# Audio tower: DCT embedding, gated phase attention and a routed expert layer

A Trainium2 kernel in Tile, and a series of changes to it. Each change is traced through the code, then its result is given.

The kernel handles 64 sequences as 16 groups of four, each group's tokens being cut into four full tiles and a tail tile. The tensor engine embeds folded frames through DCT tables, then computes values, gates and outputs, mostly as seven block products over `token_sums` operands that accumulate in shared PSUM tiles. The vector, scalar and GpSimd engines do the folding, normalisation, Tanh and Sin work between the products. The loop is pipelined: while group g runs its gate and attention, group g + 1 is embedded and group g - 1 goes through its experts and is stored to `out`. Tiles come from tagged pools with a fixed number of slots, and semaphores derived from each tile's reads and writes order the engines and the DMA queues.

## The inputs

The reference program's inputs, by name, type and shape:

~~~text
x: float32 [64, 80000]
L0_attn_Wk: float32 [512, 32]
L0_attn_bk: float32 [32]
L0_attn_Wq: float32 [512, 32]
L0_attn_bq: float32 [32]
L0_attn_Wv: float32 [512, 512]
L0_attn_bv: float32 [512]
L0_attn_set_weights: float32 [4]
L0_attn_pos_freqs: float32 [8]
L0_attn_Wg: float32 [512, 512]
L0_attn_bg: float32 [512]
L0_attn_pos_weight: float32 [1]
L0_attn_Wo: float32 [512, 512]
L0_attn_bo: float32 [512]
L0_ffn_Wg: float32 [512, 16]
L0_ffn_bg: float32 [16]
L0_ffn_We: float32 [16, 512, 512]
L0_ffn_be: float32 [16, 512]
~~~

## The kernel

This version passes the check below. Parts that the changes do not touch are left out, as marked.

~~~python
import math
from contextlib import ExitStack
from itertools import chain
import numpy as np
import concourse.bacc as bacc
import concourse.bass as bass
import concourse.tile as tile
from concourse import mybir
from concourse._compat import with_exitstack
from concourse.bass_utils import run_bass_kernel_spmd
from concourse.masks import make_identity
F32 = mybir.dt.float32
I32 = mybir.dt.int32
AF = mybir.ActivationFunctionType
ALU = mybir.AluOpType
AX = mybir.AxisListType
B, L, D = 64, 157, 512
T_IN = 80000
P = 128
C = D // P
H = D // 2
GB = 4
NG = B // GB
LP = 160
Q = P // GB
NM = LP // Q
TAIL = NM - 1
SLOT = [0, 1, 3, 4, 2]
HT = P // 2
HN = HT + 2 * P
LT = L - Q * TAIL
BLOCK = [1, 2, 3, 0, 4]
SETS, PLANES = 4, 8
F = SETS * PLANES
E = 16
EPS = 1e-5
PI = math.pi
ROUND = 1.5 * 2.0**23
SEES = [(0, 4 * Q), (Q, 4 * Q), (2 * Q, 4 * Q), (0, LP), (2 * Q, 3 * Q)]
START = [sum(hi - lo for lo, hi in SEES[:n]) for n in range(NM)]
NS = sum(hi - lo for lo, hi in SEES)
ORDER = [TAIL, *range(TAIL)]
@with_exitstack
def audio_tower(ctx: ExitStack, tc: tile.TileContext, a, out):
    nc = tc.nc
    ctx.enter_context(tc.manual_schedule())
    pool = lambda name, bufs, **kw: ctx.enter_context(tc.tile_pool(name=name, bufs=bufs, **kw))
# ... lines 48 to 53 left out
    def load(name, shape, src=None):
        t = const.tile(shape, F32, name=name, tag=name)
        nc.sync.dma_start(out=t, in_=a[name] if src is None else src)
        return t
    def psum():
        return ps_mm.tile([P, 2, 512], F32, tag="mm", name="mm")
    def bank():
        return psum()[:, 0, :]
    S = [{} for _ in range(NG)]
    sub = lambda *x: nc.vector.tensor_tensor(*x, ALU.subtract)
    add = lambda *x: nc.vector.tensor_tensor(*x, ALU.add)
    def half(x, m):
        return x[:, :, HN * m : HN * (m + 1)]
    def tile_of(x, n):
        return x[..., P * SLOT[n] : P * (SLOT[n] + 1)]
    def load_half(g, m):
        if g < NG:
            if m == 0:
                S[g]["xT"] = p1.tile([P, C, 2 * HN], F32, tag="xT", name="xT", bufs=2)
            nc.sync.dma_start(out=half(S[g]["xT"], m), in_=a["frames"][g, m])
    def fold_once(g, m, engine=nc.gpsimd):
        if g < NG:
            ft = half(S[g]["xT"], m)
            even = p2.tile([P, 2, HN], F32, tag="even", name="even")
            add(even, ft[:, :2], ft[:, 2:])
            engine.tensor_tensor(ft[:, :2], ft[:, :2], ft[:, 2:], ALU.subtract)
            S[g]["even", m] = even
    def fold_twice(g, m):
        if g < NG:
            ft, even = half(S[g]["xT"], m), S[g].pop(("even", m))
            add(ft[:, 2], even[:, 0], even[:, 1])
            sub(ft[:, 3], even[:, 0], even[:, 1])
            for n in range(2):
                to, by = ft[:, n], ft[:, 1 - n]
                nc.vector.scalar_tensor_tensor(to, by, lift[:, n : n + 1], to, ALU.mult, ALU.add)
    def load_raw(name, n, parts=(slice(None),)):
        t = p1.tile([P, C, n], F32, tag="we", name=name, bufs=GB)
        for of in parts:
            nc.sync.dma_start(out=t[:, of], in_=a[name][:, of])
        return t
    tables = p1.tile([P, 6 + C, P], F32, tag="we", name="tables", bufs=GB)
    nc.sync.dma_start(out=tables[:, :2], in_=a["tables"][:, :2])
    raw_kq = load_raw("wkq", 2 * F)
    nc.sync.dma_start(out=tables[:, 2:6], in_=a["tables"][:, 2:])
    raw_v = load_raw("wv", D, (slice(1, 2), slice(3, 4), slice(0, C, 2)))
    load_half(0, 0)
    nc.sync.dma_start(out=tables[:, 6:], in_=a["table_sums"].partition_broadcast(P))
    dct_e = load("dct_e", [P, 2, P])
    trig_o = load("trig_o", [P, 2, P + 1])
    lift = load("lift", [P, 2])
    load_half(0, 1)
    bv = load("bv", [P, D], a["bv"].partition_broadcast(P))
    raw_g = load_raw("wg", D)
    freqs = load("freqs", [2 * PLANES, 1])
    ptrig = load("ptrig", [2 * PLANES, 3])
    pos = p2.tile([2 * PLANES, LP], F32, tag="u", name="pos")
    nc.sync.dma_start(out=pos, in_=a["pos"])
    posw = load("posw", [P, 1], a["posw"].partition_broadcast(P))
    setw = load("setw", [2 * F, SETS], a["setw"].partition_broadcast(2 * F))
    setsel = load("setsel", [2 * F, SETS])
    hbg = load("hbg", [P, C], a["bg"])
    bkq = load("bkq", [P, 1])
    bo = load("bo", [P, D], a["bo"].partition_broadcast(P))
    hmask = load("hmask", [P, NS])
    load_half(1, 0)
# ... lines 119 to 121 left out
    quad = load("quad", [P, GB, E])
    rbg = load("rbg", [P, GB, E], a["rbg"].partition_broadcast(P))
    revexp = load("revexp", [P, GB, E])
    rowbase = load("rowbase", [P, 3])
    wv = const.tile([P, C, D], F32, name="wv", tag="wv")
    wg = const.tile([P, C, D], F32, name="wg", tag="wg")
    wkq = const.tile([P, C, 2 * F], F32, name="wkq", tag="wkq")
    ident = const.tile([P, P], F32, name="ident", tag="ident")
    make_identity(nc, ident)
    mean = const.tile([P, P], F32, name="mean", tag="mean")
    nc.gpsimd.memset(mean, 1.0 / D)
    power = const.tile([P, NM], F32, name="power", tag="power")
    nc.gpsimd.memset(power, -0.5)
    quarter = const.tile([P, 1], F32, name="quarter", tag="quarter")
    nc.gpsimd.memset(quarter, PI / 2)
    def warm(n):
        ps = bank()
        for _ in range(n):
            nc.tensor.matmul(ps[:, :P], ident, ident, start=True, stop=True)
    PARTS = (((0, 1), (1, 3)), ((2, 1), (3, 3)), ((4, 0),), ((5, 2),))
    def through_dct(raw, k, to, start=True, stop=True, of=(0, 1)):
        last = len(PARTS[k]) - 1
        for i, (table, r) in enumerate(PARTS[k]):
            if i in of:
                nc.tensor.matmul(
                    to,
                    tables[:, table],
                    raw[:, r],
                    start=start and i == 0,
                    stop=stop and i == last,
                    skip_group_check=not stop,
                )
    def add_up(raw, n, tag, engine=nc.vector):
        total = p1.tile([P, 2, n], F32, tag=tag, name="total")
        engine.tensor_tensor(total, raw[:, :2], raw[:, 2:], ALU.add)
        engine.tensor_tensor(total[:, 0], total[:, 0], total[:, 1], ALU.add)
        return total[:, 0]
    def less_mean(total, k, to):
        nc.tensor.matmul(to, tables[:, 6 + k], total, start=False, stop=True, skip_group_check=True)
    def means(total, ps):
        nc.tensor.matmul(ps, mean, total, start=True, stop=True)
    def centre(raw, ps, n):
        sub(raw, raw, ps.unsqueeze(1).to_broadcast([P, C, n]))
    def moments(mv, h):
        st = small.tile([P, 6], F32, tag="st", name="st", bufs=4)
        nc.vector.bn_stats(st, h)
        nc.vector.bn_aggr(mv, st)
    def deviation(rstd, var):
        nc.gpsimd.tensor_scalar(rstd, var, EPS, None, ALU.add)
        nc.gpsimd.tensor_tensor(rstd, rstd, power[:, : rstd.shape[-1]], ALU.pow)
    def shifts(mean, rstd):
        shift = small.tile([P, NM], F32, tag="shift", name="shift")[:, : rstd.shape[-1]]
        nc.gpsimd.tensor_tensor(shift, mean, rstd, ALU.mult)
        nc.gpsimd.tensor_scalar(shift, shift, -1.0, None, ALU.mult)
        return shift
    def by_tokens(ps, x, n, w):
        for c in range(C):
            nc.tensor.matmul(ps, tile_of(x[:, c], n), w[:, c, :], start=(c == 0), stop=(c == C - 1))
        return ps
    deviations = [const.tile([P, Q], F32, name=f"dev{k}", tag=f"dev{k}") for k in range(2)]
    for x in deviations:
        nc.gpsimd.memset(x, 0.0)
    def embed(g, n):
        s = S[g]
        if n == 0:
            s["res"] = {}
            s["res2"] = []
        h = psum()
        h, odd = h[:, 0, :], h[:, 1, :].rearrange("p (n j) -> p n j", n=2)
        by_r = h.rearrange("p (j r) -> p r j", r=4)
        ft = tile_of(s["xT"], n)
        for i in range(2):
            nc.tensor.matmul(by_r[:, 2 * i, :], ft[:, 2 + i], dct_e[:, i, :], start=True, stop=True)
        for i in range(2):
            nc.tensor.matmul(odd[:, i, : P + 1], ft[:, i], trig_o[:, i, :], start=True, stop=True)
        s["h", n] = h, odd
    def residual(g, n):
        s = S[g]
        if n == TAIL:
            return p1.tile([P, D], F32, tag="res_t", name="res_t", bufs=3)
        if n % 2 == 0:
            s["res2"].append(p1.tile([P, 2, D], F32, tag="res", name="res", bufs=6))
        return s["res2"][-1][:, n % 2, :]
    def embed_statistics(g, n):
        s = S[g]
        if n == 0:
            s["mv"] = small.tile([P, NM, 2], F32, tag="mv", name="mv", bufs=2)
        h, odd = s.pop(("h", n))
        s["res"][n] = r = residual(g, n)
        of_r, to_r = (x.rearrange("p (j r) -> p r j", r=4) for x in (h, r))
        sines = p2.tile([P, P + 1], F32, tag="sines", name="sines")
        nc.scalar.copy(sines, odd[:, 1, : P + 1])
        nc.scalar.copy(to_r[:, 0::2, :], of_r[:, 0::2, :])
        add(to_r[:, 1, :], odd[:, 0, :P], sines[:, :P])
        sub(to_r[:, 3, :], odd[:, 0, 1 : P + 1], sines[:, 1 : P + 1])
        moments(s["mv"][:, SLOT[n], :], r)
    def embed_deviation(g, n):
        s = S[g]
        k = slice(SLOT[n], SLOT[n] + 1)
        s["rstd", n] = rstd = deviations[g % 2][:, k]
        deviation(rstd, s["mv"][:, k, 1])
    def embed_deviations(g, of=range(NM), known=False):
        s = S[g]
        lo, hi = min(SLOT[n] for n in of), max(SLOT[n] for n in of) + 1
        rstd, mv = deviations[g % 2][:, lo:hi], s["mv"][:, lo:hi]
        if not known:
            deviation(rstd, mv[:, :, 1])
        shift = shifts(mv[:, :, 0], rstd)
        more = small.tile([P, NM], F32, tag="more", name="more", bufs=6)[:, : hi - lo]
        nc.gpsimd.tensor_scalar(more, rstd, 1.0, None, ALU.add)
        for n in of:
            k = slice(SLOT[n] - lo, SLOT[n] - lo + 1)
            s["rstd", n] = rstd[:, k]
            s["st", n] = shift[:, k], more[:, k]
    def embed_res(g, n):
        s = S[g]
        shift, more = s.pop(("st", n))
        nc.scalar.activation(s["res"][n], s["res"][n], AF.Identity, bias=shift, scale=more)
    def add_bo(g, n):
        r = S[g]["res"][n]
        nc.gpsimd.tensor_tensor(r, r, bo, ALU.add)
    def keep_deviations(g):
        turned = p2.tile([P, Q], F32, tag="turned", name="turned")
        nc.vector.transpose(turned, deviations[g % 2])
        S[g]["row"] = row = dram.tile([NM, GB, Q], F32, tag="row", name="row")
        for i in range(GB):
            nc.sync.dma_start(out=row[:, i], in_=turned[Q * i : Q * i + NM])
    def spread_deviations(g):
        s = S[g]
        s["scale"] = scale = p2.tile([P, 2, HN], F32, tag="even", name="scale")
        row = s.pop("row").rearrange("s b t -> (s b t)")
        nc.sync.dma_start(out=scale.rearrange("p m t -> p (m t)"), in_=row.partition_broadcast(P))
    def scale_all(g):
        s = S[g]
        if g == 0:
            scale = psum()
            lo = 0
            for n in (0, 1, TAIL, TAIL, 2, 3):
                rows = slice(0, P) if n != TAIL else slice(0, HT) if lo < HN - 1 else slice(HT, P)
                m, at = divmod(lo, HN)
                w = rows.stop - rows.start
                nc.tensor.transpose(
                    scale[:, m, at : at + w], s["rstd", n][rows].to_broadcast([w, P]), ident[rows, rows]
                )
                lo += w
        else:
            scale = s.pop("scale")
        for m in range(2):
            x = half(s["xT"], m)
            nc.vector.tensor_tensor(x, x, scale[:, m, :HN].unsqueeze(1).to_broadcast([P, C, HN]), ALU.mult)
    def quarters(w):
        return [[w[:, 2 * k : 2 * k + 2, n * H : (n + 1) * H] for n in range(2)] for k in range(2)]
    def weight_sums(w, t, engine=nc.vector):
        (b11, b12), (b21, b22) = quarters(w)
        less = lambda *x: engine.tensor_tensor(*x, ALU.subtract)
# ... lines 277 to 284 left out
    def factors(w, t):
        (b11, b12), (b21, b22) = quarters(w)
        return {1: b11, 2: b21, 3: b22, 4: t[3], 5: t[0], 6: t[1], 7: t[2]}
    def halves(x):
        return [[half(x, m)[:, 2 * k : 2 * k + 2] for k in range(2)] for m in range(2)]
    def alike(first, second):
        n = 2 * P
        yield first[:, :, :n], second[:, :, -n:]
        if first.shape[2] > n:
            yield first[:, :, n:], second[:, :, :-n]
    def token_sums(g, tail=True, engine=nc.vector):
        n = HN if tail else 2 * P
        blocks = S[g]["blocks"]
        (a11, a12), (a21, a22) = [[y[:, :, :n] for y in blocks[0]], [y[:, :, -n:] for y in blocks[1]]]
        S[g]["sums"] = made = {}
        def new(i):
            made[i] = p1.tile([P, 2, HN], F32, tag=f"sum{i}", name="sum")[:, :, :n]
            return made[i]
        for (to, x), (_, y) in zip(alike(new(0), a21), alike(made[0], a22)):
            engine.tensor_tensor(to, x, y, ALU.add)
        yield
        for (x, y), (_, to) in zip(alike(a11, a21), alike(a11, new(2))):
            engine.tensor_tensor(to, x, y, ALU.subtract)
        yield
        sub(new(1), made[0], a11)
        yield
        sub(new(3), a12, made[1])
        yield
    def operand(g, i):
        (a11, a12), (a21, a22) = S[g]["blocks"]
        return {1: a11, 2: a12, 4: a22}[i] if i in (1, 2, 4) else S[g]["sums"][{3: 3, 5: 0, 6: 1, 7: 2}[i]]
    ONTO = {2: 1, 4: 7, 3: 5}
    def room(g, i):
        held = S[g].setdefault("held", {})
        first = i not in ONTO
        ps = psum() if first else held.pop(ONTO[i])
        if i in ONTO.values():
            held[i] = ps
        return ps, first
    def product(g, i, fac):
        ps, first = room(g, i)
        ps = ps[:, :, :H]
        x, w = operand(g, i), fac[i]
        lhs = x[:, :, -2 * P :] if i in (4, 7) else x[:, :, : 2 * P]
        for b in range(2):
            for c in range(2):
                nc.tensor.matmul(
                    ps[:, b, :],
                    lhs[:, c, P * b : P * (b + 1)],
                    w[:, c, :],
                    start=(first and c == 0),
                    stop=(c == 1),
                    skip_group_check=not first,
                )
        return ps
# ... lines 340 to 353 left out
    def value_buffer(g, n):
        s = S[g]
        if n == TAIL:
            s["v", n] = p1.tile([P, D], F32, tag="v_t", name="v_t")
        else:
            s["v2", n // 2] = v = p1.tile([P, 2, D], F32, tag="v", name="v", bufs=2)
            for b in range(2):
                s["v", n + b] = v[:, b, :]
    def value(g, n):
        s = S[g]
        s["vps", n] = by_tokens(psum()[:, 0, :], s["xT"], n, wv)
    def keep_value(g, n):
        s = S[g]
        if n % 2 == 0:
            value_buffer(g, n)
        ps = s.pop(("vps", n))
        if g == 0:
            nc.vector.scalar_tensor_tensor(s["v", n], ps, s["rstd", n], bv, ALU.mult, ALU.add)
        else:
            add(s["v", n], ps, bv)
    def value_product(g, i):
        S[g]["ps"] = i, product(g, i, fac_v)
    def keep_product(g):
        s = S[g]
        i, ps = s.pop("ps")
        if i == 1:
            value_buffer(g, 0)
            value_buffer(g, 2)
        gather(i, ps, [[s["v2", m][:, :, n : n + H] for n in (0, H)] for m in range(2)])
    def add_bv(g, m, of=slice(0, D)):
        v = S[g]["v2", m][:, :, of]
        by = bv[:, of].unsqueeze(1).to_broadcast([P, 2, of.stop - of.start])
        nc.gpsimd.tensor_tensor(v, v, by, ALU.add)
    sigp = const.tile([P, 1], F32, name="sigp", tag="sigp")
    sigp2 = const.tile([P, 1], F32, name="sigp2", tag="sigp2")
    wvec = const.tile([2 * F, 1], F32, name="wvec", tag="wvec")
    pf = const.tile([2 * PLANES, NM, Q], F32, name="pf", tag="pf")
    kf = const.tile([P, NM, GB, Q], F32, name="kf", tag="kf")
    qf = const.tile([P, NM, GB, Q], F32, name="qf", tag="qf")
    att = const.tile([P, 2, NS], F32, name="att", tag="att")
    share = const.tile([P, NS], F32, name="share", tag="share")
    def constants():
        nc.vector.tensor_scalar(hbg, hbg, 0.5, None, ALU.mult)
        sw = lambda name, n: small.tile([2 * F, n], F32, tag=name, name=name, bufs=1)
# ... lines 398 to 402 left out
        turns = p2.tile([2 * PLANES, LP], F32, tag="even", name="turns")
        nc.vector.tensor_scalar(turns, pos, freqs, None, ALU.mult)
        for _ in range(2):
            whole = p2.tile([2 * PLANES, LP], F32, tag="be", name="whole", bufs=1)
            nc.vector.tensor_scalar(whole, turns, ROUND, ROUND, ALU.add, ALU.subtract)
            rest = p2.tile([2 * PLANES, LP], F32, tag="even", name="rest")
            nc.vector.tensor_tensor(rest, turns, whole, ALU.subtract)
            turns = rest
        folded = p2.tile([2 * PLANES, LP], F32, tag="be", name="folded", bufs=1)
# ... lines 412 to 437 left out
    all_v = t_v = const.tile([P, 4, 2, H], F32, name="t_v", tag="t_v")
    t_o = const.tile([P, 4, 2, H], F32, name="t_o", tag="t_o")
    t_g = const.tile([P, 3, 2, H], F32, name="t_g", tag="t_g")
# ... lines 441 to 443 left out
    def by_halves(ps):
        return ps[:, :, :HN]
    def project(g):
        s = S[g]
        ps = psum()[:, 0, :]
        for c in range(C):
            for k in range(2):
                nc.tensor.matmul(
                    ps[2 * F * k : 2 * F * (k + 1), :HN],
                    wkq[:, c, :],
                    half(s["xT"], k)[:, c],
                    start=(c == 0),
                    stop=(c == C - 1),
                )
        s["u"] = u = p2.tile([P, 2, HN], F32, tag="even", name="u")
        nc.scalar.activation(u[:, 0], ps[:, :HN], AF.Tanh, bias=bkq)
    def fold_phases(g):
        u = S[g]["u"]
        nc.vector.scalar_tensor_tensor(u[:, 1], u[:, 0], -1.0, u[:, 0], ALU.mult, ALU.max)
    def phasors(g, of=(0, 1)):
        u = S[g]["u"]
        for n, to in ((0, kf), (1, qf)):
            if n not in of:
                continue
            for k in range(2):
                rows = slice(2 * F * k + F * n, 2 * F * k + F * (n + 1))
                to_k = to.rearrange("p s b t -> p (s b t)")[:, HN * k : HN * (k + 1)]
                nc.scalar.activation(to_k[F : 2 * F], u[rows, 0], AF.Sin, scale=PI)
                nc.scalar.activation(to_k[:F], u[rows, 1], AF.Sin, bias=quarter[rows], scale=-PI)
    def weigh():
        nc.vector.tensor_scalar(qf[: 2 * F], qf[: 2 * F], wvec, None, ALU.mult)
    def gate_part(g, o):
        s = S[g]
        if o == 0:
            s["gT"] = p1.tile([P, C, 2 * HN], F32, tag="gT", name="gT")
        ps = psum()
        for k in range(2):
            for c in range(C):
                nc.tensor.matmul(
                    ps[:, k, :HN],
                    wg[:, c, o * P : (o + 1) * P],
                    half(s["xT"], k)[:, c],
                    start=(c == 0),
                    stop=(c == C - 1),
                )
        to = s["gT"][:, o].rearrange("p (m t) -> p m t", m=2)
        nc.scalar.activation(to, by_halves(ps), AF.Tanh, bias=hbg[:, o : o + 1], scale=0.5)
    def gate_product(g, i):
        s = S[g]
        if i == 1:
            s["gT"] = p1.tile([P, C, 2 * HN], F32, tag="gT", name="gT")
        (ps, first), rhs, w = room(g, i), operand(g, i), fac_g[i]
        for o in range(2):
            for c in range(2):
                nc.tensor.matmul(
                    ps[:, o, :HN],
                    w[:, c, o * P : (o + 1) * P],
                    rhs[:, c],
                    start=(first and c == 0),
                    stop=(c == 1),
                    skip_group_check=not first,
                )
        part = halves(s["gT"])
        if i != 2:
            gather(i, by_halves(ps), part)
        for k, m, n in ((2, 0, 0), (5, 1, 1), (3, 0, 1), (4, 1, 0)):
            if k == i:
                for o in range(2):
                    to = part[m][n][:, o]
                    c = 2 * n + o
                    of = ps[:, o, :HN] if i == 2 else to
                    nc.scalar.activation(to, of, AF.Tanh, bias=hbg[:, c : c + 1], scale=0.5)
    def scores(g):
        ps = bank()
        for n in range(NM):
            lo, hi = SEES[n]
            for i in range(GB):
                to = ps[Q * i : Q * (i + 1), START[n] : START[n] + hi - lo]
                nc.tensor.matmul(to, kf[:, SLOT[n], i], qf[:, lo // Q : hi // Q, i], start=True, stop=True)
        nc.vector.tensor_tensor(att[:, 0], ps[:, :NS], hmask, ALU.mult)
        nc.vector.tensor_tensor(att[:, 1], att[:, 0], share, ALU.add)
    def read(g, c):
        s = S[g]
        parts = [psum(), psum()]
        banks = [ps[:, b, : 2 * LP] for ps in parts for b in range(2)]
        for n in (3, 0, 1, 2, TAIL):
            for i in range(GB):
                q = slice(Q * i, Q * (i + 1))
                lo, hi = SEES[n]
                to = banks[i].rearrange("p (s t) -> p s t", s=2)[:, :, lo:hi]
                by = att[q, :, START[n] : START[n] + hi - lo]
                nc.tensor.matmul(
                    to, s["v", n][q, c * P : (c + 1) * P], by, start=(n == 3), stop=(n == TAIL)
                )
        for k, ps in enumerate(parts):
            of = slice(2 * k, 2 * k + 2)
            r = ps[:, :, : 2 * LP].rearrange("p b (s n t) -> p b s n t", s=2, n=NM)
            th = s["gT"][:, c].rearrange("p (n b t) -> p b n t", n=NM, b=GB)[:, of]
            for n, op in enumerate((ALU.mult, ALU.add)):
                nc.vector.tensor_tensor(th, r[:, :, n], th, op)
    def output_product(g, i):
        s = S[g]
        ps = product(g, i, fac_o)
        (r11, r12), (r21, r22) = ([r[:, :, n : n + H] for n in (0, H)] for r in s["res2"])
        last = g + 1 == NG
        more = lambda to, x: (nc.vector if last or g == 0 else nc.gpsimd).tensor_tensor(to, to, x, ALU.add)
        if i == 1:
            s["u"] = [p2.tile([P, 2, H], F32, tag="u", name="u") for _ in range(2)]
            nc.scalar.copy(s["u"][0], ps)
        first, second = s["u"]
        if i == 2:
            add(r11, ps, r11)
            if last:
                add_bias(g - 1, ORDER[0])
        elif i == 6:
            add(first, ps, first)
            more(r12, first)
            more(r21, first)
        elif i == 7:
            add(second, ps, first)
            more(r22, second)
        elif i == 5:
            add(r22, ps, r22)
        elif i == 3:
            add(r12, ps, r12)
        elif i == 4:
            add(r21, ps, r21)
            for of in ((2,), (3,)) if last else ((2, 3),):
                statistics2(g, of)
    def output_tail(g):
        s = S[g]
        r = s["res"][TAIL]
        add(r, by_tokens(psum()[:, 0, :], s["gT"], TAIL, wo), r)
    def statistics2(g, of):
        s = S[g]
        mv = small.tile([P, 2, 2], F32, tag="mv2", name="mv2", bufs=3)[:, : len(of)]
        for k, n in enumerate(of):
            moments(mv[:, k, :], s["res"][n])
        rstd = small.tile([P, 2], F32, tag="rstd", name="rstd", bufs=5)[:, : len(of)]
        deviation(rstd, mv[:, :, 1])
        shift = mv[:, :, 0] if at_end(g, of[0]) else shifts(mv[:, :, 0], rstd)
        for k, n in enumerate(of):
            s["st2", n] = rstd[:, k : k + 1], shift[:, k : k + 1]
    def at_end(g, n):
        return g + 1 == NG and n in (3, 0, 1)
    def normal2(g, n):
        s = S[g]
        if n == TAIL:
            x = p1.tile([P, D], F32, tag="v_t", name="x2_t")
        else:
            if n % 2 == 0:
                s["x22"] = p1.tile([P, 2, D], F32, tag="v", name="x2", bufs=2)
            x = s["x22"][:, n % 2, :]
        rstd, shift = s.pop(("st2", n))
        if at_end(g, n):
            nc.vector.tensor_scalar(x, s["res"][n], shift, rstd, ALU.subtract, ALU.mult)
        else:
            nc.scalar.activation(x, s["res"][n], AF.Identity, bias=shift, scale=rstd)
        s["x2", n] = x
    def turn_blocks(g, n):
        s = S[g]
        if n == TAIL:
            s["blocks2"] = p1.tile([P, C * GB, LP], F32, tag="gT", name="turned2")
        to = s["blocks2"].rearrange("p (q c) t -> p c q t", c=C)[..., Q * n : Q * (n + 1)]
        nc.vector.transpose(to, s.pop(("x2", n)).rearrange("p (c q t) -> p c q t", c=C, q=GB))
    def move_blocks(g):
        s = S[g]
        x = p1.tile([P, GB, C, LP], F32, tag="x2T", name="x2T")
        of = s["blocks2"].rearrange("p (q c) t -> p q c t", c=C)
        moves = [(b, q) for b in range(GB) for q in range(GB)]
        for k, (b, q) in enumerate(moves):
            if k == 10:
                yield
            queue = nc.sync if k < 10 else nc.gpsimd
            queue.dma_start(out=x[Q * q : Q * (q + 1), b], in_=of[Q * b : Q * (b + 1), q])
        s["x2T"] = x.rearrange("p b c t -> p c b t")
        yield
    def turn_x2(g, n, copy=nc.scalar.copy):
        s = S[g]
        if n == TAIL:
            x = p1.tile([P, C, 2 * HN], F32, tag="xT", name="x2T_last", bufs=2)
            s["x2T"] = x.rearrange("p c (b t) -> p c b t", b=GB)
        x, tr = s.pop(("x2", n)), bank()
        for c in range(C):
            nc.tensor.transpose(tr[:, c * P : (c + 1) * P], x[:, c * P : (c + 1) * P], ident)
        copy(s["x2T"][:, :, :, Q * n : Q * (n + 1)], tr.rearrange("p (c b t) -> p c b t", c=C, b=GB))
    def xsum(g, lo, hi):
        total = p2.tile([P, C * GB], F32, tag="xsum", name="xsum")
        nc.vector.tensor_reduce(total, S[g]["blocks2"][:, :, lo:hi], AX.X, ALU.add)
        return total
    def route(g):
        s = S[g]
        s["early"] = xsum(g, 0, 2 * Q)
    def route_own(g):
# ... lines 638 to 640 left out
        part = p2.tile([P, E, C * GB], F32, tag="u", name="part")
        nc.vector.tensor_tensor(part, rwq, total.unsqueeze(1).to_broadcast([P, E, C * GB]), ALU.mult)
        each = p2.tile([P, E], F32, tag="each", name="each")
        nc.vector.tensor_reduce(each, part, AX.X, ALU.add)
        own = p2.tile([P, GB, E], F32, tag="own", name="own")
        nc.vector.tensor_tensor(own, quad, each.unsqueeze(1).to_broadcast([P, GB, E]), ALU.mult)
        s["own"] = own.rearrange("p b e -> p (b e)")
    def route_all(g):
        s = S[g]
        ps = bank()[:, : GB * E]
        nc.tensor.matmul(ps, mean, s.pop("own"), start=True, stop=True)
        s["all"] = ps.rearrange("p (b e) -> p b e", b=GB), D / L
    def route_tokens(g):
# ... lines 654 to 661 left out
    def route_sum(g):
        s = S[g]
        s["tot"] = tot = p2.tile([P, 1], F32, tag="tot", name="tot")
        nc.vector.tensor_reduce(tot, s.pop("each"), AX.X, ALU.add)
    def route_spread(g):
        s = S[g]
        ps = bank()[:, :P]
        nc.tensor.matmul(ps, s.pop("tot").to_broadcast([P, P]), ident, start=True, stop=True)
        s["all"] = ps.rearrange("p (b e) -> p b e", b=GB)[:, :, :E], 1.0 / L
    t = lambda name, shape, dt=F32: p2.tile(shape, dt, tag=name, name=name)
# ... lines 672 to 685 left out
    def fetch(g, rooms=(), parts=1, between=lambda: None):
        s = S[g]
        ws = [
            rooms[b] if b < len(rooms) else p1.tile([P, C * D], F32, tag="we", name="we", bufs=GB) for b in range(GB)
# ... lines 690 to 706 left out
    def pick_gate(g):
        s = S[g]
        logit, top, rev = (s.pop(k) for k in ("logit", "top", "rev"))
        nc.vector.tensor_tensor(logit, logit, over(top), ALU.subtract)
        nc.scalar.activation(logit, logit, AF.Exp)
        expf = t("expf", [P, 1])
        for i in range(GB):
            q = slice(Q * i, Q * (i + 1))
            nc.vector.tensor_scalar(expf[q], rev[q, i : i + 1], -1.0, float(E), ALU.mult, ALU.add)
        s["expi"] = expi = t("expi", [P, 1], I32)
        nc.vector.tensor_copy(expi, expf)
        den = t("den", [P, 1])
        for i in range(GB):
            q = slice(Q * i, Q * (i + 1))
            nc.vector.tensor_reduce(den[q], logit[q, i], AX.X, ALU.add)
        s["gate"] = gate = t("gate", [P, 1])
        nc.vector.reciprocal(gate, den)
    def bias(g):
        s = S[g]
        s["be"] = be = p2.tile([P, D], F32, tag="be", name="be", bufs=1)
        nc.gpsimd.indirect_dma_start(
            out=be,
            out_offset=None,
            in_=a["be"],
            in_offset=bass.IndirectOffsetOnAxis(ap=s["expi"], axis=0),
        )
    def add_bias(g, n):
        s = S[g]
        nc.vector.scalar_tensor_tensor(s["res"][n], s["be"], s["gate"], s["res"][n], ALU.mult, ALU.add)
# ... lines 736 to 745 left out
    def expert_out(g, n, ps):
# ... lines 747 to 749 left out
        for i in range(GB):
            for lo, hi in ((0, Q),) if n < TAIL else ((0, Q // 2), (Q // 2, LT)):
                queue = nc.sync if g + 1 < NG or i % 2 == 0 else nc.scalar
                if g + 2 == NG and n in ORDER[1:4]:
                    queue = nc.gpsimd
                queue.dma_start(out=out[GB * g + i, at + lo : at + hi, :], in_=o[Q * i + lo : Q * i + hi, :])
    def expert(g, n, between=lambda c: None):
        ps = psum()
        for c in range(C):
            between(c)
            expert_chunk(g, n, c, ps[:, 0, :])
        between(C)
        expert_out(g, n, ps[:, 0, :])
    def first_values():
        consts = constants()
        warm(8)
        new_kq = bank()[:, : C * 2 * F].rearrange("p (c n) -> p c n", c=C)
        for k in range(C):
            through_dct(raw_kq, k, new_kq[:, k], start=k == 0, stop=False)
        total_kq = add_up(raw_kq, 2 * F, "sum2")
        made = [psum(), psum()]
        of = [ps[:, b, :] for ps in made for b in range(2)]
        for i in range(2):
            for k in range(2):
                through_dct(raw_v, k, of[k], stop=False, of=(i,))
        total = add_up(raw_v, D, "x2T")
        total_g = add_up(raw_g, D, "gT", nc.gpsimd)
        for k in range(2, C):
            through_dct(raw_v, k, of[k], stop=False)
        for m in range(2):
            fold_once(0, m, nc.vector)
            fold_twice(0, m)
        for k in range(C):
            less_mean(total, k, of[k])
            if k % 2:
                nc.scalar.copy(wv[:, k - 1 : k + 1], made[k // 2])
        for k in range(C):
            less_mean(total_kq, k, new_kq[:, k])
        nc.scalar.copy(wkq, new_kq)
        embed(0, 0)
        embed(0, 1)
        embed_statistics(0, 0)
        embed_deviation(0, 0)
        embed_statistics(0, 1)
        embed_deviation(0, 1)
        value(0, 0)
        value(0, 1)
        keep_value(0, 0)
        embed(0, 2)
        embed(0, 3)
        keep_value(0, 1)
        embed_statistics(0, 2)
        embed_deviation(0, 2)
        embed_statistics(0, 3)
        embed_deviation(0, 3)
        next(consts)
        fold_once(1, 0)
        value(0, 2)
        embed(0, TAIL)
        embed_statistics(0, TAIL)
        embed_deviation(0, TAIL)
        embed_deviations(0, known=True)
        keep_value(0, 2)
        value(0, 3)
        mean_g = bank()
        means(total_g, mean_g)
        centre(raw_g, mean_g, D)
        fold_twice(1, 0)
        for n in range(NM):
            embed_res(0, n)
        value(0, TAIL)
        keep_value(0, 3)
        keep_value(0, TAIL)
        scale_all(0)
        next(consts)
        made = [psum(), psum()]
        for k in range(C):
            through_dct(raw_g, k, made[k // 2][:, k % 2])
        nc.scalar.copy(wg[:, :2], made[0])
        fold_once(1, 1)
        embed(1, 0)
        project(0)
        nc.scalar.copy(wg[:, 2:], made[1])
        fold_phases(0)
        embed_statistics(1, 0)
        embed(1, 1)
        next(consts)
        phasors(0, (0,))
        next(consts)
        embed_statistics(1, 1)
        phasors(0, (1,))
    def first_gate():
        made = chain(weight_sums(wv, t_v), weight_sums(wo, t_o))
        def weights():
            next(made)
            next(made)
        gate_part(0, 0)
        weigh()
        fold_twice(1, 1)
        add_bo(0, 0)
        gate_part(0, 1)
        weights()
        scores(0)
        embed(1, 2)
        embed_statistics(1, 2)
        for n in (1, 2, 3, TAIL):
            add_bo(0, n)
        weights()
        weights()
        gate_part(0, 2)
        for n in (3, TAIL):
            embed(1, n)
            embed_statistics(1, n)
        embed_deviations(1)
        keep_deviations(1)
# ... lines 865 to 871 left out
    def project_and_values(g):
        project(g)
        made = S[g].pop("made")
        turn_blocks(g - 1, TAIL)
        turn_blocks(g - 1, 2)
# ... lines 877 to 881 left out
        normal2(g - 1, 1)
        value(g, TAIL)
        next(made)
        if g == 1:
            for n in (2, 3, TAIL):
                add_bo(g, n)
        turn_blocks(g - 1, 0)
        keep_value(g, TAIL)
        turn_blocks(g - 1, 1)
        moves = move_blocks(g - 1)
        next(moves)
        S[g - 1]["late"] = xsum(g - 1, 2 * Q, L)
        value_product(g, 2)
        keep_product(g)
        add_bv(g, 0, slice(0, H))
        next(moves)
        phasors(g)
        value_product(g, 6)
        keep_product(g)
# ... lines 901 to 905 left out
        keep_product(g)
        next(made)
        fold_once(g + 1, 0)
        value_product(g, 4)
        keep_product(g)
# ... lines 911 to 915 left out
        weigh()
        fold_twice(g + 1, 0)
    def gate(g):
        ahead = g + 1 < NG
        for i in (1, 6, 2, 7, 5, 4, 3):
            gate_product(g, i)
            if i == 1:
                pick_gate(g - 1)
                bias(g - 1)
                fold_once(g + 1, 1)
                add_bv(g, 0, slice(H, D))
                add_bv(g, 1)
            if i == 5:
                if not ahead:
                    scores(g)
                fold_twice(g + 1, 1)
            for n in {6: (0,), 2: (1,), 3: (2, 3, TAIL)}.get(i, ()) if ahead else ():
                embed(g + 1, n)
                embed_statistics(g + 1, n)
    def experts_and_embedding(g):
        new = g + 1
        scores(g)
        embed_deviations(new)
        add_bias(g - 1, TAIL)
        add_bias(g - 1, 0)
        expert(g - 1, TAIL)
        load_half(g + 2, 0)
        load_half(g + 2, 1)
        for n in (1, 2, 3):
            add_bias(g - 1, n)
        for n in range(NM):
            embed_res(new, n)
        expert(g - 1, 0)
        keep_deviations(new)
        expert(g - 1, 1)
        spread_deviations(new)
    def attention(g):
        ahead = g + 1 < NG
        if ahead and g > 0:
            for n in range(NM):
                add_bo(g + 1, n)
        if g == 0:
            for _ in weight_sums(wg, t_g, nc.gpsimd):
                pass
        for c in range(C):
            read(g, c)
            if c == 1 and ahead and g > 0:
                expert(g - 1, 2)
        S[g]["blocks"] = halves(S[g]["gT"])
        made = token_sums(g, tail=False)
        if g == 0:
            for n in (0, 1):
                add_bo(1, n)
        for i in (1, 2, 6, 7, 5, 4, 3):
            output_product(g, i)
            if i == 1:
                for _ in range(3):
                    next(made)
                if ahead:
                    scale_all(g + 1)
                output_tail(g)
                statistics2(g, (TAIL,))
            elif i == 6:
                normal2(g, TAIL)
            elif i == 7:
                next(made)
            elif i == 5 and ahead:
                S[g + 1]["blocks"] = halves(S[g + 1]["xT"])
                S[g + 1]["made"] = later = token_sums(g + 1, engine=nc.gpsimd)
                next(later)
                next(later)
            if i == 5 and 0 < g and ahead:
                expert(g - 1, 3)
        for of in ((0, 1),) if ahead else ((0,), (1,)):
            statistics2(g, of)
        normal2(g, 2)
        normal2(g, 3)
        if not ahead:
            normal2(g, 0)
    for g in range(NG):
# ... lines 996 to 998 left out
        else:
# ... lines 1000 to 1003 left out
            else:
                S[g]["rwg"] = rwg = p2.tile([P, C, Q], F32, tag="sines", name="rwg")
                nc.sync.dma_start(out=rwg, in_=a["rwg"])
        attention(g)
    g = NG - 1
    expert(g - 1, ORDER[0])
    normal2(g, 1)
    turn_x2(g, TAIL)
# ... lines 1012 to 1015 left out
    spare = p1.tile([P, C, 2 * HN], F32, tag="xT", name="spare", bufs=2)
    flat = [x.rearrange("p c o -> p (c o)") for x in (wv, wg, spare)]
    flat[2] = flat[2][:, : C * D]
    def biases():
        pick_gate(g)
        bias(g)
    def routes(c):
        if c == 1:
            route_tokens(g)
            route_sum(g)
        elif c == 2:
            route_spread(g)
            pick(g)
            fetch(g, [*flat, all_v.rearrange("p i c o -> p (i c o)")], 2, biases)
# ... lines 1030 to 1048 left out
def _constants():
# ... lines 1050 to 1061 left out
    def trig(half, n, turn):
        rows = np.array([[-1.0, -turn, PI / 2]] * half + [[1.0, turn, 0.0]] * half)
        return np.tile(rows, (n, 1)).astype(np.float32)
# ... lines 1065 to 1069 left out
    setsel = np.tile(np.repeat(np.eye(SETS), PLANES, axis=0), (2, 1))
# ... lines 1071 to 1073 left out
    return {
# ... lines 1075 to 1080 left out
        "pos": f(np.tile(at, (2 * PLANES, 1))),
        "hmask": f(0.5 * np.tile(np.concatenate(masks, axis=1), (GB, 1))),
        "setsel": f(setsel),
        "quad": f(np.repeat(np.kron(np.eye(GB), np.ones((Q, 1)))[:, :, None], E, axis=2)),
        "revexp": f(np.tile(E - np.arange(E), (P, GB, 1))),
        "rowbase": f(np.stack([n * (np.arange(P) + P * E) + k for n, k in ((1, 0), (2, 0), (2, 1))], axis=1)),
    }
def _rows(w):
    return np.ascontiguousarray(w.reshape(C, P, w.shape[-1]).transpose(1, 0, 2))
def _fourths(w):
    return np.ascontiguousarray(w.reshape(P, C, w.shape[-1]))
def _quarters(w):
    return np.ascontiguousarray(np.tile(w.reshape(C, GB, Q, E).transpose(2, 3, 1, 0), (GB, 1, 1, 1)).reshape(P, E, C * GB))
def _frames(x):
    x = np.pad(x, [(0, 0), (0, LP * D - T_IN)]).reshape(NG, GB, NM, Q, C, P)
    x = np.stack([x[..., 0, :], x[..., 1, ::-1], x[..., 3, ::-1], x[..., 2, :]], axis=4)
    x = x[:, :, np.array(BLOCK)[np.argsort(SLOT)]].transpose(0, 5, 4, 2, 1, 3).reshape(NG, P, C, 2, HN)
    return np.ascontiguousarray(x.transpose(0, 3, 1, 2, 4))
def kernel(**inputs):
    w = {k.removeprefix("L0_"): np.asarray(v) for k, v in inputs.items()}
    wk, wq, bk, bq = (w[f"attn_{k}"] for k in ("Wk", "Wq", "bk", "bq"))
    arrays = {
# ... lines 1103 to 1116 left out
        "rbg": np.tile(w["ffn_bg"], (GB, 1)),
# ... lines 1118 to 1124 left out
    aps = {
        k: nc.dram_tensor(f"in_{k}", v.shape, mybir.dt.from_np(v.dtype), kind="ExternalInput").ap()
        for k, v in arrays.items()
    }
    out = nc.dram_tensor("out", (B, L, D), F32, kind="ExternalOutput").ap()
# ... lines 1130 to 1134 left out
~~~

## The check

Each version is built for the chip and then run in the instruction-level simulator with its race detector on. The run must end, and the outputs must be finite and agree with the reference within bounds. A version can fail by a data race (a PSUM bank conflict among them), a semaphore race, a deadlock, NaN or inf, wrong values, a read of memory that it has not written, or a refusal by the build. The simulator fills memory that was never written with NaN and refuses most reads of bytes that still belong to an earlier tile. Tile gives a tile its slot at its first write; tiles of one tag take their slots in the order in which the code first writes them, while other ready work may be reordered; a deadlock over slots is found when the kernel is built.

## Change 1, to the kernel above

~~~diff
--- before.py
+++ after.py
@@ -492,13 +492,15 @@
         s = S[g]
         if i == 1:
             s["gT"] = p1.tile([P, C, 2 * HN], F32, tag="gT", name="gT")
+            nc.gpsimd.memset(s["gT"][:, :, HN - (Q - LT) : HN], 0.0)
         (ps, first), rhs, w = room(g, i), operand(g, i), fac_g[i]
+        width = HN if i in (4, 7) else HN - (Q - LT)
         for o in range(2):
             for c in range(2):
                 nc.tensor.matmul(
-                    ps[:, o, :HN],
+                    ps[:, o, :width],
                     w[:, c, o * P : (o + 1) * P],
-                    rhs[:, c],
+                    rhs[:, c, :width],
                     start=(first and c == 0),
                     stop=(c == 1),
                     skip_group_check=not first,
~~~

The change narrows the matmuls of gate_product for products 1, 2, 3, 5 and 6 to HN - (Q - LT) columns and zeroes the matching columns of gT by a memset. Two things are to be checked: whether gather and the Tanh activation read only ps columns that the matmuls of that tile wrote, and whether the columns left out hold padding alone in each narrowed operand's token order.

Product 1 draws a new tile through `room`, and its matmuls write `ps[:, o, :width]` with width = 320 - 3 = 317. Product 2 pops that same tile, since `ONTO` maps 2 to 1, and adds to the same 317 columns. The readers keep their width: `gather(i, by_halves(ps), part)` is handed `ps[:, :, :HN]`, 320 columns, and at i == 2 the Tanh reads `of = ps[:, o, :HN]`. The memset clears columns of `gT` in SBUF, and none of `ps`.

In half 0, columns 317 to 319 end batch 1's 32 tail columns, of which LT = 29 are real. `alike` gives sum0, and through it sum1 and sum3, the same order, with batch 3's padding there. Products 4 and 7 stand in half 1's order and keep HN, so no real token loses a term.

The break is at the readers. Columns 317 to 319 of both banks are never written in this `mm` tile, so their bytes still belong to the tiles that held the slot earlier, and reading them is refused. They stand for padding, so it is the read itself that breaks.

Verdict: it reads memory that it has not written, or goes out of bounds.

Result: the version read memory that it had not written, or went out of bounds.

~~~text
RuntimeError: Attempt to read data for psum tensor mm_999 (id: 51) accessed memory that's potentially conflicting with
  - mm_687 (line 59, id: 36)
  - mm_756 (line 59, id: 40)
~~~

## Change 2, to the kernel above

~~~diff
--- before.py
+++ after.py
@@ -97,10 +97,10 @@
     nc.sync.dma_start(out=tables[:, 2:6], in_=a["tables"][:, 2:])
     raw_v = load_raw("wv", D, (slice(1, 2), slice(3, 4), slice(0, C, 2)))
     load_half(0, 0)
-    nc.sync.dma_start(out=tables[:, 6:], in_=a["table_sums"].partition_broadcast(P))
     dct_e = load("dct_e", [P, 2, P])
     trig_o = load("trig_o", [P, 2, P + 1])
     lift = load("lift", [P, 2])
+    nc.sync.dma_start(out=tables[:, 6:], in_=a["table_sums"].partition_broadcast(P))
     load_half(0, 1)
     bv = load("bv", [P, D], a["bv"].partition_broadcast(P))
     raw_g = load_raw("wg", D)
@@ -610,14 +610,10 @@
         s = S[g]
         x = p1.tile([P, GB, C, LP], F32, tag="x2T", name="x2T")
         of = s["blocks2"].rearrange("p (q c) t -> p q c t", c=C)
-        moves = [(b, q) for b in range(GB) for q in range(GB)]
-        for k, (b, q) in enumerate(moves):
-            if k == 10:
-                yield
-            queue = nc.sync if k < 10 else nc.gpsimd
-            queue.dma_start(out=x[Q * q : Q * (q + 1), b], in_=of[Q * b : Q * (b + 1), q])
+        for b in range(GB):
+            for q in range(GB):
+                nc.sync.dma_start(out=x[Q * q : Q * (q + 1), b], in_=of[Q * b : Q * (b + 1), q])
         s["x2T"] = x.rearrange("p b c t -> p c b t")
-        yield
     def turn_x2(g, n, copy=nc.scalar.copy):
         s = S[g]
         if n == TAIL:
@@ -888,13 +884,11 @@
         turn_blocks(g - 1, 0)
         keep_value(g, TAIL)
         turn_blocks(g - 1, 1)
-        moves = move_blocks(g - 1)
-        next(moves)
+        move_blocks(g - 1)
         S[g - 1]["late"] = xsum(g - 1, 2 * Q, L)
         value_product(g, 2)
         keep_product(g)
         add_bv(g, 0, slice(0, H))
-        next(moves)
         phasors(g)
         value_product(g, 6)
         keep_product(g)
@@ -925,20 +919,24 @@
                 fold_once(g + 1, 1)
                 add_bv(g, 0, slice(H, D))
                 add_bv(g, 1)
-            if i == 5:
-                if not ahead:
-                    scores(g)
+            elif i == 5:
+                scores(g)
                 fold_twice(g + 1, 1)
-            for n in {6: (0,), 2: (1,), 3: (2, 3, TAIL)}.get(i, ()) if ahead else ():
-                embed(g + 1, n)
-                embed_statistics(g + 1, n)
+                if ahead:
+                    embed(g + 1, 0)
+                    embed_statistics(g + 1, 0)
+            elif i == 4 and ahead:
+                add_bias(g - 1, TAIL)
+                add_bias(g - 1, 0)
+                embed(g + 1, 1)
+                embed_statistics(g + 1, 1)
     def experts_and_embedding(g):
         new = g + 1
-        scores(g)
+        expert(g - 1, TAIL)
+        for n in (2, 3, TAIL):
+            embed(new, n)
+            embed_statistics(new, n)
         embed_deviations(new)
-        add_bias(g - 1, TAIL)
-        add_bias(g - 1, 0)
-        expert(g - 1, TAIL)
         load_half(g + 2, 0)
         load_half(g + 2, 1)
         for n in (1, 2, 3):
~~~

The change loads table_sums later, issues all of move_blocks on the sync queue, and moves scores, two add_bias calls and the embed calls between gate and experts_and_embedding. Two things are to be checked: whether psum() has slots for scores and embed while products 7 and 5 are held, and whether all sixteen moves into x2T are ordered before expert reads it.

In gate, product 2 pops tile 1, and after product 5 `held` keeps two `mm` tiles, 7 and 5. At i == 5 scores takes a third, freed by its vector read into `att[:, 0]`; embed(g + 1, 0) then takes one, freed by the reads in embed_statistics. Neither release waits for product 4 or 3. At i == 4 tile 7 has been popped, so embed(g + 1, 1) runs beside tile 5 alone, and the other three embeds run with nothing held. Three slots suffice, and the pool has them: first_values keeps `new_kq` and both tiles of `made` open together.

Without its two `yield` lines move_blocks is an ordinary function, so the bare call issues 4 x 4 = 16 transfers and sets `s["x2T"]`. Each writes its own 32 partitions of one b of `x`. A reader depends on each write's completion, so nothing rests on order within the sync queue. The calls expert(g - 1, ...) begin in experts_and_embedding, after that function. The later `table_sums` load still precedes first_values, where `less_mean` reads it.

Verdict: it passes the check.

Result: the version passed the check.

## Change 3, to the kernel above

~~~diff
--- before.py
+++ after.py
@@ -546,7 +546,7 @@
         ps = product(g, i, fac_o)
         (r11, r12), (r21, r22) = ([r[:, :, n : n + H] for n in (0, H)] for r in s["res2"])
         last = g + 1 == NG
-        more = lambda to, x: (nc.vector if last or g == 0 else nc.gpsimd).tensor_tensor(to, to, x, ALU.add)
+        more = lambda to, x: add(to, to, x)
         if i == 1:
             s["u"] = [p2.tile([P, 2, H], F32, tag="u", name="u") for _ in range(2)]
             nc.scalar.copy(s["u"][0], ps)
@@ -925,9 +925,9 @@
                 fold_once(g + 1, 1)
                 add_bv(g, 0, slice(H, D))
                 add_bv(g, 1)
+            if i == 5 and not ahead:
+                scores(g)
             if i == 5:
-                if not ahead:
-                    scores(g)
                 fold_twice(g + 1, 1)
             for n in {6: (0,), 2: (1,), 3: (2, 3, TAIL)}.get(i, ()) if ahead else ():
                 embed(g + 1, n)
@@ -949,6 +949,11 @@
         keep_deviations(new)
         expert(g - 1, 1)
         spread_deviations(new)
+    def value_sums(g):
+        S[g]["blocks"] = halves(S[g]["xT"])
+        S[g]["made"] = made = token_sums(g, engine=nc.gpsimd)
+        next(made)
+        next(made)
     def attention(g):
         ahead = g + 1 < NG
         if ahead and g > 0:
@@ -961,6 +966,9 @@
             read(g, c)
             if c == 1 and ahead and g > 0:
                 expert(g - 1, 2)
+                scale_all(g + 1)
+                value_sums(g + 1)
+                expert(g - 1, 3)
         S[g]["blocks"] = halves(S[g]["gT"])
         made = token_sums(g, tail=False)
         if g == 0:
@@ -969,23 +977,16 @@
         for i in (1, 2, 6, 7, 5, 4, 3):
             output_product(g, i)
             if i == 1:
-                for _ in range(3):
+                for _ in range(4):
                     next(made)
-                if ahead:
-                    scale_all(g + 1)
+                if g == 0:
+                    scale_all(1)
                 output_tail(g)
                 statistics2(g, (TAIL,))
             elif i == 6:
                 normal2(g, TAIL)
-            elif i == 7:
-                next(made)
-            elif i == 5 and ahead:
-                S[g + 1]["blocks"] = halves(S[g + 1]["xT"])
-                S[g + 1]["made"] = later = token_sums(g + 1, engine=nc.gpsimd)
-                next(later)
-                next(later)
-            if i == 5 and 0 < g and ahead:
-                expert(g - 1, 3)
+            elif i == 5 and g == 0:
+                value_sums(1)
         for of in ((0, 1),) if ahead else ((0,), (1,)):
             statistics2(g, of)
         normal2(g, 2)
~~~

The change puts the output sums on the vector engine, takes all token_sums steps at product 1, and for middle groups moves scale_all, the next group's sums and expert(g - 1, 3) into the read loop. Two things are to be checked: whether token_sums(g) can obtain sum0 and sum2 after value_sums(g + 1) writes them, and whether scale_all(g + 1) follows every reader of the unscaled xT.

Group 1 is the first with `g > 0` and `ahead`. At c == 1 of its read loop value_sums(2) runs two steps of token_sums, which write sum0 and sum2 of group 2. Tag "sum0" of `p1` names no bufs of its own, while "xT" and "v" of that pool ask for bufs=2, so it has the pool's own count, one slot. Its tile is operand 5 of group 2, so it stays live until gate_product(2, 5), in gate(2), after attention(1) has ended.

After the read loop `made = token_sums(g, tail=False)` is group 1's own generator, and at product 1 the first `next(made)` needs a new sum0. That add waits for the slot. The slot waits for gate_product(2, 5) on the tensor engine, which stands behind output_product(1, 6). Product 6 reads sum1, made by `sub(new(1), made[0], a11)` from the very sum0 that cannot be written. One slot, two live tiles: the circle closes at sum0, and sum2, held for product 7, would meet the same.

scale_all(2) is in order: the embeds of group 2, which read the unscaled `xT`, all stand in gate(1), ahead of attention(1).

Verdict: it deadlocks.

Result: the version deadlocked.

~~~text
DeadlockException: Deadlock detected!
Tile sum_1436 (needed by I-1437, InstTensorTensor from kernel.py::304) is waiting for a slot of tag 'sum0' of pool 'p1' (bufs=1); all of that tag's slots are held by sum_1348.
If the tiles on a line above must be live at the same time, raise bufs= for their tag or give some of them another tag.
  line 1131, in kernel: with tile.TileContext(nc) as tc:
~~~

## Change 4, on top of change 2

~~~diff
--- before.py
+++ after.py
@@ -97,6 +97,7 @@
     nc.sync.dma_start(out=tables[:, 2:6], in_=a["tables"][:, 2:])
     raw_v = load_raw("wv", D, (slice(1, 2), slice(3, 4), slice(0, C, 2)))
     load_half(0, 0)
+    nc.sync.dma_start(out=tables[:, 6:], in_=a["table_sums"].partition_broadcast(P))
     dct_e = load("dct_e", [P, 2, P])
     trig_o = load("trig_o", [P, 2, P + 1])
     lift = load("lift", [P, 2])
@@ -610,10 +611,14 @@
         s = S[g]
         x = p1.tile([P, GB, C, LP], F32, tag="x2T", name="x2T")
         of = s["blocks2"].rearrange("p (q c) t -> p q c t", c=C)
-        for b in range(GB):
-            for q in range(GB):
-                nc.sync.dma_start(out=x[Q * q : Q * (q + 1), b], in_=of[Q * b : Q * (b + 1), q])
+        moves = [(b, q) for b in range(GB) for q in range(GB)]
+        for k, (b, q) in enumerate(moves):
+            if k == 10:
+                yield
+            queue = nc.sync if k < 10 else nc.gpsimd
+            queue.dma_start(out=x[Q * q : Q * (q + 1), b], in_=of[Q * b : Q * (b + 1), q])
         s["x2T"] = x.rearrange("p b c t -> p c b t")
+        yield
     def turn_x2(g, n, copy=nc.scalar.copy):
         s = S[g]
         if n == TAIL:
@@ -884,11 +889,13 @@
         turn_blocks(g - 1, 0)
         keep_value(g, TAIL)
         turn_blocks(g - 1, 1)
-        move_blocks(g - 1)
+        moves = move_blocks(g - 1)
+        next(moves)
         S[g - 1]["late"] = xsum(g - 1, 2 * Q, L)
         value_product(g, 2)
         keep_product(g)
         add_bv(g, 0, slice(0, H))
+        next(moves)
         phasors(g)
         value_product(g, 6)
         keep_product(g)
@@ -957,8 +964,8 @@
                 pass
         for c in range(C):
             read(g, c)
-            if c == 1 and ahead and g > 0:
-                expert(g - 1, 2)
+        if ahead and g > 0:
+            expert(g - 1, 2)
         S[g]["blocks"] = halves(S[g]["gT"])
         made = token_sums(g, tail=False)
         if g == 0:
~~~

The change adds a table_sums load before dct_e beside the existing one, splits move_blocks again between the sync and gpsimd queues, and calls expert(g - 1, 2) after the read loop. Two things are to be checked: whether both writes of tables[:, 6:] are ordered before less_mean reads it, and whether all sixteen moves read blocks2 before its gT slot is reused.

The two loads are the same statement, `nc.sync.dma_start(out=tables[:, 6:], in_=a["table_sums"].partition_broadcast(P))`, one before dct_e and one after lift. They name the same bytes, so the second is recorded as a write after a write and waits for the first to complete. The Trainium skill (DMA: Bandwidth & Descriptors) says that sharing a queue gives no such order. `less_mean` is traced later, in first_values, and depends on the last write. Equal values land twice.

move_blocks is a generator again. The first `next(moves)` issues k = 0 to 9 on sync; the second issues the remaining six on gpsimd and sets `s["x2T"]`. Both calls stand in project_and_values(g), while the next tile of tag "gT" is drawn in gate_product(g, 1), inside gate(g). A slot is released after all accessors of its tile, so the first write of that `gT` waits for all sixteen completions.

expert(g - 1, 2) after the loop needs one `mm` tile when none is held, and project_and_values(g + 1), which refills `x2T`, comes later.

Verdict: it passes the check.

Result: the version passed the check.

## Change 5, on top of change 2

~~~diff
--- before.py
+++ after.py
@@ -878,9 +878,6 @@
         normal2(g - 1, 1)
         value(g, TAIL)
         next(made)
-        if g == 1:
-            for n in (2, 3, TAIL):
-                add_bo(g, n)
         turn_blocks(g - 1, 0)
         keep_value(g, TAIL)
         turn_blocks(g - 1, 1)
@@ -913,6 +910,8 @@
         ahead = g + 1 < NG
         for i in (1, 6, 2, 7, 5, 4, 3):
             gate_product(g, i)
+            if g == 1 and i in (6, 2, 7):
+                add_bo(g, {6: 2, 2: 3, 7: TAIL}[i])
             if i == 1:
                 pick_gate(g - 1)
                 bias(g - 1)
@@ -957,8 +956,8 @@
                 pass
         for c in range(C):
             read(g, c)
-            if c == 1 and ahead and g > 0:
-                expert(g - 1, 2)
+        if ahead and g > 0:
+            expert(g - 1, 2)
         S[g]["blocks"] = halves(S[g]["gT"])
         made = token_sums(g, tail=False)
         if g == 0:
~~~

The change moves three add_bo calls of group 1 from project_and_values into gate, and calls expert(g - 1, 2) after the read loop instead of inside it. Two things are to be checked: whether every res of group 1 receives bo exactly once before output_product and output_tail use it, and whether expert(g - 1, 2) still precedes each reuse of the slots it reads.

attention(0) gives blocks 0 and 1 of group 1 their bias through `add_bo(1, n)`. Blocks 2, 3 and TAIL now get it in gate(1): the loop visits 6, 2 and 7 once each, and `{6: 2, 2: 3, 7: TAIL}[i]` names each block once. The guard `g == 1` keeps other groups out; groups 2 to 15 get all five from `add_bo(g + 1, n)` in attention(g) under `ahead and g > 0`. In attention(1) output_product adds products onto `res2`, and output_tail onto `s["res"][TAIL]`. Both stand after gate(1), so their vector adds depend on the GpSimd adds into the same tiles.

expert(g - 1, 2) now follows read(g, 3). The `x2T` of group g - 1 is replaced by move_blocks(g), called in project_and_values(g + 1). Tag "res" has six slots at two tiles a group, and group g + 2's are first written in gate(g + 1) and experts_and_embedding(g + 1); all of these come later. add_bias(g - 1, 2) ran in experts_and_embedding(g). `held` is empty here and the tiles of read are freed by their own vector reads, so the `mm` tile of expert is available.

Verdict: it passes the check.

Result: the version passed the check.

## Change 6, to the kernel above

~~~diff
--- before.py
+++ after.py
@@ -546,7 +546,7 @@
         ps = product(g, i, fac_o)
         (r11, r12), (r21, r22) = ([r[:, :, n : n + H] for n in (0, H)] for r in s["res2"])
         last = g + 1 == NG
-        more = lambda to, x: (nc.vector if last or g == 0 else nc.gpsimd).tensor_tensor(to, to, x, ALU.add)
+        more = lambda to, x: add(to, to, x)
         if i == 1:
             s["u"] = [p2.tile([P, 2, H], F32, tag="u", name="u") for _ in range(2)]
             nc.scalar.copy(s["u"][0], ps)
@@ -925,9 +925,9 @@
                 fold_once(g + 1, 1)
                 add_bv(g, 0, slice(H, D))
                 add_bv(g, 1)
+            if i == 5 and not ahead:
+                scores(g)
             if i == 5:
-                if not ahead:
-                    scores(g)
                 fold_twice(g + 1, 1)
             for n in {6: (0,), 2: (1,), 3: (2, 3, TAIL)}.get(i, ()) if ahead else ():
                 embed(g + 1, n)
@@ -969,7 +969,7 @@
         for i in (1, 2, 6, 7, 5, 4, 3):
             output_product(g, i)
             if i == 1:
-                for _ in range(3):
+                for _ in range(4):
                     next(made)
                 if ahead:
                     scale_all(g + 1)
@@ -977,15 +977,11 @@
                 statistics2(g, (TAIL,))
             elif i == 6:
                 normal2(g, TAIL)
-            elif i == 7:
-                next(made)
             elif i == 5 and ahead:
                 S[g + 1]["blocks"] = halves(S[g + 1]["xT"])
                 S[g + 1]["made"] = later = token_sums(g + 1, engine=nc.gpsimd)
                 next(later)
                 next(later)
-            if i == 5 and 0 < g and ahead:
-                expert(g - 1, 3)
         for of in ((0, 1),) if ahead else ((0,), (1,)):
             statistics2(g, of)
         normal2(g, 2)
~~~

The change puts the output sums on the vector engine, takes all four token_sums steps at product 1, and deletes the expert(g - 1, 3) call from attention. Two things are to be checked: whether every block of every group is still passed to expert and stored to out, and whether the sum3 slot is free when the fourth next(made) writes it.

For group g - 1, experts_and_embedding(g) calls expert for TAIL, 0 and 1, and the read loop of attention(g) calls it for 2. The deleted line, `expert(g - 1, 3)` under `i == 5 and 0 < g and ahead`, passed block 3 for g = 1 to 14, that is for groups 0 to 13. expert reaches `out` through expert_out, which stores rows 0 to Q of each of four sequences when n < TAIL. The loss is 14 x 4 x 32 = 1,792 rows. `BLOCK[3]` is 0, so `_frames` puts tokens 0 to 31 of each sequence in that tile: these are real tokens, not padding.

The fourth `next(made)` runs `sub(new(3), a12, made[1])`. The sum3 tile of `xT` that precedes it was last an operand in gate_product(g, 3), before attention(g), so the slot is free, and output_product(g, 3) reads the new tile later.

What decides is the missing store. `out` is an output that nothing fills beforehand, so those rows keep the NaN of unwritten memory; a chip would return whatever lay there.

Verdict: it produces NaN or inf.

Result: the version produced NaN or inf.

~~~text
output 0 (64, 157, 512): relative error nan (under 2e-2 is asked for); farthest at (0, 0, 0): nan for -4.020345687866211; 917504 of 5144576 elements are not finite
~~~

## Change 7, to the kernel above

~~~diff
--- before.py
+++ after.py
@@ -925,9 +925,9 @@
                 fold_once(g + 1, 1)
                 add_bv(g, 0, slice(H, D))
                 add_bv(g, 1)
+            if i == 5 and not ahead:
+                scores(g)
             if i == 5:
-                if not ahead:
-                    scores(g)
                 fold_twice(g + 1, 1)
             for n in {6: (0,), 2: (1,), 3: (2, 3, TAIL)}.get(i, ()) if ahead else ():
                 embed(g + 1, n)
@@ -961,6 +961,7 @@
             read(g, c)
             if c == 1 and ahead and g > 0:
                 expert(g - 1, 2)
+                expert(g - 1, 3)
         S[g]["blocks"] = halves(S[g]["gT"])
         made = token_sums(g, tail=False)
         if g == 0:
@@ -969,7 +970,7 @@
         for i in (1, 2, 6, 7, 5, 4, 3):
             output_product(g, i)
             if i == 1:
-                for _ in range(3):
+                for _ in range(4):
                     next(made)
                 if ahead:
                     scale_all(g + 1)
@@ -977,15 +978,11 @@
                 statistics2(g, (TAIL,))
             elif i == 6:
                 normal2(g, TAIL)
-            elif i == 7:
-                next(made)
             elif i == 5 and ahead:
                 S[g + 1]["blocks"] = halves(S[g + 1]["xT"])
                 S[g + 1]["made"] = later = token_sums(g + 1, engine=nc.gpsimd)
                 next(later)
                 next(later)
-            if i == 5 and 0 < g and ahead:
-                expert(g - 1, 3)
         for of in ((0, 1),) if ahead else ((0,), (1,)):
             statistics2(g, of)
         normal2(g, 2)
~~~

The change moves expert(g - 1, 3) into the read loop beside expert(g - 1, 2), takes all four token_sums steps at product 1, and rewrites the scores condition in gate. Two things are to be checked: whether expert(g - 1, 3) has its biased res, its x2T and a psum() slot at that point, and whether the sum3 slot is free when the fourth next(made) writes it.

experts_and_embedding(g) runs add_bias(g - 1, n) for n in (1, 2, 3) before attention(g) begins, so block 3 of `res` is biased. The `x2T` of group g - 1 is completed by the second `next(moves)` in project_and_values(g), and its slot is refilled only in project_and_values(g + 1). At c == 1 nothing is in `held`: gate's products 2, 4 and 3 have popped 1, 7 and 5. The two tiles of read(g, 1) are freed by vector operations already issued, and each expert call draws a single `mm` tile, so no tile there waits on a later one.

The generator has four yields, so four `next(made)` calls are legal; the fourth writes sum3 by `sub(new(3), a12, made[1])`. It moves from product 7 to product 1, past products 2, 6 and 7, whose operands are a12, sum1 and sum2. The previous sum3 served gate_product(g, 3), before attention(g), so its slot is free. The new tile is read by output_product(g, 3). The two `if i == 5` tests still call scores for the last group alone, then fold_twice.

Verdict: it passes the check.

Result: the version passed the check.
